# A change to a kernel

A Trainium2 kernel in raw Bass. Each change is traced through the code before it is run; then its result is given, and at the end why.

## The inputs

From the reference program:

~~~python
kernel_name = 'mk_audio_tower_d2_tok_audfeat1024_r4_3ebbc2'
~~~

The reference program's inputs, by name, type and shape:

~~~text
x: float32 [64, 375, 256]
L0_tok_conv_w: float32 [256, 256, 2]
L0_tok_conv_b: float32 [256]
L0_tok_ln_gamma: float32 [256]
L0_tok_ln_beta: float32 [256]
L0_attn_qkv_proj: float32 [768, 256]
L0_attn_qkv_bias: float32 [768]
L0_attn_out_proj: float32 [256, 256]
L0_attn_out_bias: float32 [256]
L0_ffn_w_gate: float32 [704, 256]
L0_ffn_w_up: float32 [704, 256]
L0_ffn_w_down: float32 [256, 704]
L1_attn_omega: float32 [64, 64]
L1_attn_wq: float32 [1024, 256]
L1_attn_wk: float32 [1024, 256]
L1_attn_wv: float32 [1024, 256]
L1_attn_wo: float32 [256, 1024]
L1_attn_bo: float32 [256]
L1_ffn_ln_gamma: float32 [256]
L1_ffn_ln_beta: float32 [256]
L1_ffn_fc1_q: int32 [256, 1024]
L1_ffn_fc1_scales: float32 [2, 1024]
L1_ffn_fc1_bias: float32 [1024]
L1_ffn_fc2_q: int32 [1024, 256]
L1_ffn_fc2_scales: float32 [8, 256]
L1_ffn_fc2_bias: float32 [256]
~~~

## The kernel

This version passes the check below. Parts that the changes do not touch are left out, as marked.

~~~python
import numpy as np
from contextlib import ExitStack
import concourse.bass as bass
from concourse import mybir
fp32 = mybir.dt.float32
fp32r = mybir.dt.float32r
int32 = mybir.dt.int32
ALU = mybir.AluOpType
ACT = mybir.ActivationFunctionType
AX = mybir.AxisListType
BATCH, SEQ, DM = 64, 375, 256
TOK = (SEQ + 1) // 2
EPS = 1e-5
KC = DM // 128
H0, D0 = 16, DM // 16
PAIRS = H0 // 2
SCALE0 = D0 ** -0.5
F0 = 704
GW = F0 // 2
BLOCK = 16
F0C = [(c * 128, min(128, F0 - c * 128)) for c in range((F0 + 127) // 128)]
WROWS = 88
VW = 2 * (D0 + 1)
MAGIC = 1.5 * 2.0 ** 22
EXPONENT = 0x7F800000
SLOPE = 2.0 ** 22 - 1.0
NUDGE = 1.0 + 2.0 ** -22
TILES = TOK // 2
H1, D1 = 16, 64
INNER = H1 * D1
CH = INNER // 128
F1 = 1024
FC = F1 // 128
GROUP = 128
SLOTS = BATCH // 2
HEAD = 128
TAIL = 64
OV = TOK - TAIL
# ... lines 39 to 45 stand in the diff
PAIR = 2 * 128
RING = 4
def wait_for(eng, sem, count, last, per=1):
    if isinstance(count, int):
        count = min(count, last)
        if count <= 0:
            return
    eng.wait_ge(sem, count * per)
class Steps:
    def __init__(self, eng, sem, tile, per):
        self.eng, self.sem, self.base, self.n, self.per = eng, sem, tile * per, 0, per
    def add(self, instruction):
        instruction.then_inc(self.sem, 1)
        self.n += 1
    def wait(self):
        self.eng.wait_ge(self.sem, self.base + self.n)
    def wait_alone(self, seen):
        self.wait()
        self.eng.sem_inc(seen, 1)
    def end(self):
        assert self.n == self.per, (self.n, self.per)
def blocks(ap):
    return ap.rearrange("p (b k) -> p b k", k=BLOCK)
SCALE_OPS, ROUND_OPS, ROUND2_OPS = 4, 4, 2
FP4_OPS = SCALE_OPS + 1 + ROUND_OPS + 1
def fp4_scales(dve, st, x, small, rows, width, gain=1.0):
    amax, scale, inv = (small[:rows, k, :width // BLOCK] for k in range(3))
    st.add(dve.tensor_reduce(amax, blocks(x), AX.X, ALU.max, apply_absolute_value=True))
    st.wait()
    st.add(dve.tensor_scalar(scale, amax, 1.0 / (6.0 * gain), 1e-12, ALU.mult, ALU.max))
    st.wait()
    st.add(dve.tensor_scalar(inv, scale, gain * NUDGE, None, ALU.mult))
    st.wait()
    st.add(dve.reciprocal(inv, inv))
def fp4_scaled(eng, out, x, small, k, rows, width):
    nb = width // BLOCK
    return eng.tensor_tensor(blocks(out), blocks(x),
                             small[:rows, k, :nb].unsqueeze(2).broadcast_to([rows, nb, BLOCK]), ALU.mult)
def fp4_round(dve, st, v, m, out):
    st.add(dve.tensor_scalar(m.bitcast(int32), v.bitcast(int32), EXPONENT, None, ALU.bitwise_and))
    st.wait()
    st.add(dve.tensor_scalar(m, m, 1.0, MAGIC, ALU.max, ALU.mult))
    st.wait()
    st.add(dve.tensor_tensor(v, v, m, ALU.add))
    st.wait()
    st.add(dve.tensor_tensor(out, v, m, ALU.subtract))
def fp4_round2(dve, st, v, m, out):
    st.add(dve.scalar_tensor_tensor(v, m, MAGIC, v, ALU.max, ALU.subtract))
    st.wait()
    st.add(dve.scalar_tensor_tensor(out, m, MAGIC, v, ALU.max, ALU.subtract))
def fp4_quantize(dve, st, x, small, m, rows, width):
    fp4_scales(dve, st, x, small, rows, width)
    st.wait()
    st.add(fp4_scaled(dve, x, x, small, 2, rows, width))
    st.wait()
    fp4_round(dve, st, x, m[:rows, :width], x)
    st.wait()
    st.add(fp4_scaled(dve, x, x, small, 1, rows, width))
def audio_tower(nc, x, conv_w, conv_b, tok_g, tok_b, qkv_w, q_b, k_b, v_b, out_w, out_b, gate_w, up_w,
                down_w, omega, wq, wk, wv, wo, bo, ln_g, ln_b, fc1_q, fc1_s, fc1_b, fc2_q, fc2_s, fc2_b, out):
    h2_dram = nc.dram_tensor("h2_scratch", (BATCH, TOK, DM), fp32, kind="Internal").ap()
    with ExitStack() as ctx:
        ident = ctx.enter_context(nc.sbuf_tensor("ident", [128, 128], fp32))
        eps = ctx.enter_context(nc.sbuf_tensor("eps", [128, 4], fp32))
        exponent = ctx.enter_context(nc.sbuf_tensor("exponent", [128, 4], fp32))
        w1_memory = ctx.enter_context(ExitStack())
        w1 = {n: w1_memory.enter_context(nc.sbuf_tensor(n, s, fp32, side="right")) for n, s in (
            ("wq_sb", [128, KC, INNER]), ("wk_sb", [128, KC, INNER]), ("wv_sb", [128, KC, INNER]),
            ("wo_sb", [128, CH, DM]))}
        w1_loaded = ctx.enter_context(nc.semaphore("w1_loaded"))
        layer0(nc, x, conv_w, conv_b, tok_g, tok_b, qkv_w, q_b, k_b, v_b, out_w, out_b, gate_w, up_w, down_w,
               h2_dram, ident, eps, exponent, w1, w1_loaded, wq, wk, wv, wo)
        layer1(nc, omega, bo, ln_g, ln_b, fc1_q, fc1_s, fc1_b, fc2_q, fc2_s, fc2_b, h2_dram, out, ident,
               eps, exponent, w1, w1_memory, w1_loaded)
def row_bc(ap, rows):
    return ap.rearrange("(a n) -> a n", a=1).broadcast_to([rows, ap.shape[0]])
def layer0(nc, x, conv_w, conv_b, tok_g, tok_b, qkv_w, q_b, k_b, v_b, out_w, out_b, gate_w, up_w, down_w,
           h2_dram, ident, eps, exponent, w1, w1_loaded, wq, wk, wv, wo):
    with ExitStack() as ctx:
        def sb(name, shape, dt=fp32):
            return ctx.enter_context(nc.sbuf_tensor(name, shape, dt))
        def sem(name):
            return ctx.enter_context(nc.semaphore(name))
# ... lines 129 to 171 left out
        wload, wconst, vones, wfold, vbias = (sem(n) for n in ("wload", "wconst", "vones", "wfold", "vbias"))
        wgate_loaded, wup_loaded, wdown_loaded = sem("wgate_loaded"), sem("wup_loaded"), sem("wdown_loaded")
        wquant, wtrans, wcopied = sem("wquant"), sem("wtrans"), sem("wcopied")
# ... lines 175 to 272 left out
        S = {n: sem(n) for n in (
# ... lines 274 to 284 left out
        def wait(eng, name, count, per=1):
# ... lines 286 to 307 left out
        with nc.Block() as block:
# ... lines 309 to 329 left out
            def _(pe):
# ... lines 331 to 357 left out
                def scores(t):
# ... lines 359 to 361 left out
                    for c in range(KC):
                        for r in range(2):
                            for n in range(2):
                                p = slice(64 * r, 64 * r + 64)
# ... lines 366 to 471 left out
            def _(act):
# ... lines 473 to 492 left out
                def v_copy(t, par):
                    wait(act, "v_done", t)
                    wait(act, "pv_done", t - 2)
                    for e in range(2):
                        p = slice(64 * e, 64 * e + 64)
# ... lines 498 to 673 left out
                        row_moments(n_st, 1)
                    if exists(t, 2):
                        row_statistics(h_st, 2, h1[par][:])
                    if exists(t, 0):
                        ln1_normalize(t)
                    if exists(t, 2):
                        row_moments(h_st, 2)
                        x_st = xq_normalize(t - 2, par)
                    if exists(t, 3):
                        glu(t - 3, 1)
                    if exists(t, 2):
                        xq_scales(t - 2, x_st)
                    if exists(t, 3):
                        hq_scales(t - 3)
                    if exists(t, 2):
                        xq_scaled(x_st)
                    if exists(t, 4):
                        h2_add(t - 4, par)
                    if exists(t, 2):
                        xq_round(t - 2, x_st)
                    if exists(t, 3):
                        hq_round(t - 3)
                slots(dve, slot)
            @block.gpsimd
            def _(pool):
                def rsqrt(t, k):
                    name = f"rs{k}"
                    pool.tensor_tensor(rstd[:, k, :], moments[:, k, 1:2], eps[:, 0:1], ALU.add).then_inc(S[name], 1)
                    pool.wait_ge(S[name], 2 * t + 1)
                    pool.tensor_tensor(rstd[:, k, :], rstd[:, k, :], exponent[:, 0:1], ALU.pow).then_inc(S[name], 1)
                def slot(t, par):
                    if exists(t, 4):
                        wait(pool, "hqb_step", t - 3, ROUND2_OPS)
                        fp4_scaled(pool, hq[:], hq[:], small, 1, 128, F0).then_inc(S["hq_ready"], 1)
                    if exists(t, 0):
                        wait(pool, "y_step", t + 1, YS)
                        rsqrt(t, 0)
                        wait(pool, "ln0", t + 1)
                        pool.tensor_tensor(h0[:], h0[:], tokg_bc[:], ALU.mult).then_inc(S["gb_step"], 1)
                        pool.wait_ge(S["gb_step"], 3 * t + 1)
                        pool.tensor_tensor(h0[:], h0[:], tokb_bc[:], ALU.add).then_inc(S["gb_step"], 1)
                        wait(pool, "st1", t + 1, ST1)
                        rsqrt(t, 1)
                    if exists(t, 2):
                        wait(pool, "h1_step", t - 1, H1S)
                        rsqrt(t - 2, 2)
                    if exists(t, 0):
                        pool.wait_ge(S["gb_step"], 3 * t + 2)
                        wait_step(pool, "h1_step", t - 2, H1S, 1)
                        pool.tensor_tensor(h0b[par][:], h0[:], outb_bc[:], ALU.add).then_inc(S["gb_step"], 1)
                    if exists(t, 3):
                        wait(pool, "hqa_step", t - 2, SCALE_OPS)
                        fp4_scaled(pool, hh[:], hh[:], small, 2, 128, F0).then_inc(S["hv_ready"], 1)
                    if exists(t, 2):
                        wait(pool, "xq_step", t - 1, XQ)
                        fp4_scaled(pool, xq[:], xq[:], small_x, 1, 128, DM).then_inc(S["xq_ready"], 1)
                slots(pool, slot)
def product3(pe, out, lhs, rhs, start, stop):
    pe.matmul(out, lhs[0], rhs[1], start=start, stop=False)
    pe.matmul(out, lhs[1], rhs[0], start=False, stop=False)
    return pe.matmul(out, lhs[0], rhs[0], start=False, stop=stop)
def layer1(nc, omega, bo, ln_g, ln_b, fc1_q, fc1_s, fc1_b, fc2_q, fc2_s, fc2_b, h2_dram, out, ident, eps, exponent,
           w1, w1_memory, w1_loaded):
    GCH = SLOTS * CH
    with ExitStack() as ctx:
        def sb(name, shape, dt=fp32):
            return ctx.enter_context(nc.sbuf_tensor(name, shape, dt))
        def split(name, shape):
            return sb(name + "_hi", shape, fp32r), sb(name + "_lo", shape, fp32r)
        def sem(name):
            return ctx.enter_context(nc.semaphore(name))
        wq, wk, wv = (split(n, [128, KC, INNER]) for n in ("wq", "wk", "wv"))
        wo = split("wo", [128, CH, DM])
        fc1_w = sb("fc1_w", [128, KC, F1], fp32r)
        fc2 = split("fc2", [128, FC, DM])
        om, norm2 = split("omega2", [128, 128]), sb("norm2", [128, 128], fp32r)
        mask = sb("mask", [128, ST])
        bo_bc, lng_bc, lnb_bc, fc2b_bc = (sb(n, [128, DM]) for n in ("bo_bc", "lng_bc", "lnb_bc", "fc2b_bc"))
        fc1b, fc1s = sb("fc1b", [128, FC]), sb("fc1s", [128, KC * FC])
        A, B, SC = (ctx.enter_context(nc.psum_tensor(n, [128, 2, 512], fp32)) for n in ("bA", "bB", "bS"))
# ... lines 754 to 759 stand in the diff
            q2 = tmp.enter_context(nc.sbuf_tensor("q2", [128, FC, DM], int32))
            w2 = tmp.enter_context(nc.sbuf_tensor("w2", [128, FC, DM], fp32))
            omega2 = tmp.enter_context(nc.sbuf_tensor("omega2", [128, 128], fp32))
            half = tmp.enter_context(nc.sbuf_tensor("half", [128, 128], fp32))
            with nc.Block() as block:
                @block.sync
                def _(sp):
                    sp.dma_start(q1[:], fc1_q.rearrange("(c p) n -> p c n", p=GROUP)).then_inc(q1_loaded, 16)
                    sp.dma_start(q2[:], fc2_q.rearrange("(c p) n -> p c n", p=GROUP)).then_inc(q2_loaded, 16)
                    sp.dma_start(w2[:].rearrange("p c n -> p (c n)"),
                                 row_bc(fc2_s.rearrange("c n -> (c n)"), 128)).then_inc(s2_loaded, 16)
                    for dst, src in ((bo_bc, bo), (lng_bc, ln_g), (lnb_bc, ln_b), (fc2b_bc, fc2_b)):
                        sp.dma_start(dst[:], row_bc(src, 128)).then_inc(cload, 16)
                    sp.dma_start(fc1b[:], fc1_b).then_inc(cload, 16)
                    sp.dma_start(fc1s[:], fc1_s).then_inc(cload, 16)
                    sp.wait_ge(cconst, 1)
                    for h in range(2):
                        p = slice(64 * h, 64 * h + 64)
                        sp.dma_start(omega2[p, p], omega).then_inc(cload, 16)
                @block.gpsimd
                def _(pool):
                    pool.memset(omega2[:], 0.0).then_inc(cconst, 1)
                    pool.memset(mask[:], 1.0 / D1).then_inc(cconst, 1)
                    pool.wait_ge(cconst, 2)
                    for i in range(2):
                        for o, n, first in ((HEADS[i], HEAD, 0), (TAILS[i], TAIL, OV)):
                            m = mask[:, o:o + n]
# ... lines 787 to 799 stand in the diff
                        act.activation(dst, src, ACT.Copy).then_inc(csplit, 1)
                    act.wait_ge(w1_loaded, 16 * 4)
                    for w, name in ((wq, "wq_sb"), (wk, "wk_sb"), (wv, "wv_sb"), (wo, "wo_sb")):
                        high(w[0][:], w1[name][:])
                    act.wait_ge(cload, 16 * 8)
                    high(om[0][:], omega2[:])
                    act.wait_ge(cstep, 3)
                    high(norm2[:], half[:])
                    act.wait_ge(cstep, 6)
                    high(fc2[0][:], w2[:])
                @block.vector
                def _(dve):
                    def low(dst, src, hi, n):
# ... lines 813 to 818 stand in the diff
                        dve.memset(half[p, p], -0.5).then_inc(cstep, 1)
                    dve.wait_ge(q1_loaded, 16)
                    dve.tensor_scalar(fc1_w[:], q1[:], -128.0, None, ALU.add).then_inc(cstep, 1)
                    dve.wait_ge(s2_loaded, 16)
                    dve.tensor_scalar(w2[:], w2[:], 0.25, None, ALU.mult).then_inc(cstep, 1)
                    dve.wait_ge(q2_loaded, 16)
                    dve.wait_ge(cstep, 5)
                    dve.scalar_tensor_tensor(w2[:], q2[:], -128.0, w2[:], ALU.add, ALU.mult).then_inc(cstep, 1)
                    dve.wait_ge(cload, 16 * 8)
                    dve.tensor_scalar(fc2b_bc[:], fc2b_bc[:], 0.5, None, ALU.mult).then_inc(cstep, 1)
                    for n, (w, name) in enumerate(((wq, "wq_sb"), (wk, "wk_sb"), (wv, "wv_sb"), (wo, "wo_sb"))):
                        low(w[1], w1[name][:], w[0], n + 1)
                    low(om[1], omega2[:], om[0], 5)
                    dve.wait_ge(cstep, 6)
                    low(fc2[1], w2[:], fc2[0], 7)
        w1_memory.close()
        hx, xn, x4 = sb("hx", [128, QT, DM]), sb("xn", [128, QT, DM]), sb("x4", [128, QT, DM])
        h3 = [sb(f"h3_{i}", [128, QT, DM]) for i in range(2)]
        res = [sb(f"res{i}", [128, QT, DM]) for i in range(2)]
        xT, hT = split("xT1", [128, KC, NT]), split("hT", [128, KC, NT])
        V = sb("V", [128, QT, H1 * VH])
        qk = split("qk", [128, 2, NT])
        sq, sqs = sb("sq", [128, 2, NT]), split("sqs", [128, 2, NT])
        phi = [sb(f"phi{i}", [128, 2, NT]) for i in range(2)]
        aT = [sb(f"aT{i}", [128, 2, ST]) for i in range(2)]
        den, att = sb("den", [128, QT, 2]), sb("att1", [128, QT, 2, D1])
        attT = split("attT1", [128, RING, NT])
        pre, tanh_y = ([sb(f"{n}{i}", [128, NT]) for i in range(2)] for n in ("pre", "tanh_y"))
        yT = split("yT", [128, RING, NT])
        stats, moments, rstd = sb("stats1", [128, 3, QT, 6]), sb("moments1", [128, 3, QT, 2]), sb("rstd1", [128, 3, QT])
        with nc.Block() as block:
            @block.gpsimd
            def _(pool):
                pool.memset(V[:], 1.0).then_inc(cconst, 1)
        S = {n: sem(n) for n in (
            "stats_seen", "scores_seen", "h2_loaded", "stat3", "rs3", "xn_ready", "h3_start", "xn_transposed", "xT_hi", "xT_lo",
            "v_done", "v_copied_dve", "v_copied_act", "qk_done", "qk_hi", "qk_lo", "sq_hi", "sq_lo", "proj_done",
            "phi_ready", "s_done", "aT_ready", "av_done", "att1_step", "att1_transposed", "attT_hi", "attT_lo",
            "wo_done", "h3_added", "stat4", "rs4", "x4_ready", "res_step", "stat5", "rs5", "h5_ready", "h5_gb",
            "hT_transposed", "hT_hi", "hT_lo", "fc1_done", "pre_step0", "pre_step1", "tanh_done", "y_ready", "y_hi",
            "y_lo", "fc2_done", "out_ready", "out_stored0", "out_stored1")}
        def has_slot(s):
            return not isinstance(s, int) or 0 <= s < SLOTS
        def has_chunk(g):
            return not isinstance(g, int) or 0 <= g < GCH
        def wait(eng, name, slot_count, per=1):
            wait_for(eng, S[name], slot_count, SLOTS, per)
        def wait_g(eng, name, chunk_count, per=1):
            wait_for(eng, S[name], chunk_count, GCH, per)
        def slots(eng, step):
            last = 3 + (SLOTS - 5) // 2 * 2
            def slot(s, par):
                for c in range(CH):
                    step(s, c, par)
            for s in range(-1, 3):
                slot(s, s % 2)
            with eng.Fori(3, last, 2) as s:
                slot(s, 1)
                slot(s + 1, 0)
            for s in range(last, SLOTS + 3):
                slot(s, s % 2)
        def places(s, par):
            p = [[None] * 3 for _ in range(CH)]
            for j in range(4):
                p[2 * j][0] = ("v", s, j)
                p[(2 * j + 7) % CH][0] = ("wo", s if j == 0 else s - 1, j, par if j == 0 else 1 - par)
            for f, (c, n) in enumerate(((2, 1), (2, 2), (3, 1), (4, 1), (4, 2), (5, 2), (6, 1), (7, 2))):
                p[c][n] = ("fc1", s - 2, f)
            p[3][2], p[5][1] = ("fc2", s - 2, 0, par), ("fc2", s - 2, 1, par)
            p[0][1], p[1][2] = ("fc2", s - 3, 2, 1 - par), ("fc2", s - 3, 3, 1 - par)
            p[1][1], p[7][1] = ("h5", s - 2), ("xn", s + 1)
            return p
        def run_place(table, s, c, n, par, lag=0):
            n = 3 * c + n - lag
            if n < 0:
                n, s, par = n + 3 * CH, s - 1, 1 - par
            piece = places(s, par)[n // 3][n % 3]
            if piece and piece[0] in table and has_slot(piece[1]):
                table[piece[0]](*piece[1:])
        def tiles_flat(q):
            return A_flat[:, DM * q:DM * (q + 1)]
        with nc.Block() as block:
            @block.sync
            def _(sp):
                def step(s, c, par):
                    if c == 1 and has_slot(s + 1):
                        wait(sp, "xn_ready", s + 1, QT)
                        wait(sp, "h3_start", s + 1)
                        sp.dma_start(hx[:, 0:2, :], h2_dram[bass.ds((s + 1) * 2, 2), 0:HEAD, :].rearrange("b t d -> t b d"))\
                            .then_inc(S["h2_loaded"], 16)
                        for i in range(2):
                            sp.dma_start(hx[64 * i:64 * i + 64, 2, :],
                                         h2_dram[bass.ds((s + 1) * 2 + i, 1), OV:TOK, :].rearrange("b t d -> (b t) d"))\
                                .then_inc(S["h2_loaded"], 16)
                    if c == 2 and has_slot(s - 3):
                        wait(sp, "out_ready", s - 2, 8)
                        r, stored = res[1 - par], S[f"out_stored{1 - par}"]
                        sp.dma_start(out[bass.ds((s - 3) * 2, 2), 0:HEAD, :].rearrange("b t d -> t b d"), r[:, 0:2, :])\
                            .then_inc(stored, 16)
                        for i in range(2):
                            sp.dma_start(out[bass.ds((s - 3) * 2 + i, 1), HEAD:TOK, :].rearrange("b t d -> (b t) d"),
                                         r[64 * i + HEAD - OV:64 * i + 64, 2, :]).then_inc(stored, 16)
                slots(sp, step)
                for par in range(2):
                    sp.wait_ge(S[f"out_stored{par}"], 48 * ((SLOTS + 1 - par) // 2))
            @block.tensor
            def _(pe):
                read = [[], []]
                def bank_free(i):
                    for name, count in read[i]:
                        pe.wait_ge(S[name], count)
                    read[i].clear()
                def c1_qk(s, c, g):
                    if c == 0:
                        wait(pe, "xT_hi", s + 1, KC)
                        wait(pe, "xT_lo", s + 1, KC)
                    for i, w in enumerate((wq, wk)):
                        bank_free(i)
                        for k in range(KC):
                            last = product3(pe, A[:, i, 0:NT], [x[:, k, 128 * c:128 * (c + 1)] for x in w],
                                            [x[:, k, :] for x in xT], k == 0, k == KC - 1)
                        last.then_inc(S["qk_done"], 1)
                        read[i].extend((("qk_hi", 4 * g + (3 + i)), ("qk_lo", 2 * g + (1 + i))))
                def c2_proj(g):
                    wait_g(pe, "qk_lo", g + 1, 2)
                    wait_g(pe, "sq_lo", g + 1)
                    wait_g(pe, "phi_ready", g)
                    for i in range(2):
                        o = B[:, i, 0:NT]
                        product3(pe, o, [x[:] for x in om], [x[:, i, :] for x in qk], True, False)
                        pe.matmul(o, norm2[:], sqs[1][:, i, :], start=False, stop=False)
                        last = pe.matmul(o, norm2[:], sqs[0][:, i, :], start=False, stop=True)
                    last.then_inc(S["proj_done"], 1)
                def c3_scores(g, b):
                    wait_g(pe, "phi_ready", g + 1)
                    wait_g(pe, "aT_ready", g)
                    pe.sem_inc(S["scores_seen"], 1)
                    for i in range(2):
                        q = slice(QC * i, QC * (i + 1))
                        for o in range(0, HEAD, 64):
                            k = slice(HEADS[i] + o, HEADS[i] + o + 64)
                            for h in range(2):
                                p = slice(64 * h, 64 * h + 64)
                                pe.matmul(SC[o:o + 64, h, q], phi[b][p, 1, k], phi[b][p, 0, q], start=True, stop=True)
                    for i in range(2):
# ... lines 964 to 970 stand in the diff
                    wait_g(pe, "aT_ready", g + 1)
                    wait_g(pe, "att1_step", g, 3)
                    if c % 2 == 0:
                        pe.wait_ge(S["v_copied_dve"], sg * 4 + (c // 2 + 1))
                        pe.wait_ge(S["v_copied_act"], sg * 4 + (c // 2 + 1))
                    for h in range(2):
                        v = slice((2 * c + h) * VH, (2 * c + h + 1) * VH)
                        def dst(q):
                            return slice((2 * q + h) * VH, (2 * q + h + 1) * VH)
                        for i in range(2):
                            for o in range(0, HEAD, 64):
                                pe.matmul(O[o:o + 64, dst(i)], aT[b][:, h, HEADS[i] + o:HEADS[i] + o + 64], V[:, i, v],
                                          start=True, stop=True)
                        for i in range(2):
                            p = slice(64 * i, 64 * i + 64)
                            pe.matmul(O[p, dst(2)], aT[b][:, h, TAILS[i]:TAILS[i] + TAIL], V[:, i, v],
# ... lines 987 to 993 stand in the diff
                    wait_g(pe, "attT_hi", g)
                    wait_g(pe, "attT_lo", g)
                    for q in range(QT):
                        last = pe.transpose(TR[:, 128 * q:128 * (q + 1)], att[:, q, :, :], ident[:])
                    last.then_inc(S["att1_transposed"], 1)
                def v_pair(s, j):
                    for q in range(QT):
                        if q % 2 == 0:
                            bank_free(q // 2)
                        for k in range(KC):
                            last = product3(pe, tiles_flat(q), [x[:, k, XROW[q]:XROW[q] + 128] for x in xT],
                                            [x[:, k, PAIR * j:PAIR * (j + 1)] for x in wv], k == 0, k == KC - 1)
                        if q >= 1:
                            last.then_inc(S["v_done"], 1)
                    read[0].append(("v_copied_act", s * 4 + (j + 1)))
                    read[1].append(("v_copied_dve", s * 4 + (j + 1)))
                def transpose_rows(src, done):
                    for k in range(KC):
                        bank_free(k)
                        for q in range(QT):
                            last = pe.transpose(A[:, k, 128 * q:128 * (q + 1)], src[:, q, 128 * k:128 * (k + 1)], ident[:])
                        last.then_inc(S[done], 1)
                def xn_transpose(s):
                    wait(pe, "xn_ready", s + 1, QT)
                    for k in range(KC):
                        bank_free(k)
                        for q in range(QT):
                            last = pe.transpose(A[:, k, XROW[q]:XROW[q] + 128], xn[:, q, 128 * k:128 * (k + 1)], ident[:])
                        last.then_inc(S["xn_transposed"], 1)
                    for k in range(KC):
                        read[k].extend((("xT_hi", s * 2 + (k + 1)), ("xT_lo", s * 2 + (k + 1))))
                def h5_transpose(s):
                    wait(pe, "h5_gb", s + 1, 2)
                    transpose_rows(x4, "hT_transposed")
                    for k in range(KC):
                        read[k].extend((("hT_hi", s * 2 + (k + 1)), ("hT_lo", s * 2 + (k + 1))))
                def fc1(s, f):
                    if f == 0:
                        wait(pe, "hT_hi", s + 1, KC)
                        wait(pe, "hT_lo", s + 1, KC)
                    for k in range(KC):
                        bank_free(k)
                        w = fc1_w[:, k, 128 * f:128 * (f + 1)]
                        pe.matmul(A[:, k, 0:NT], w, hT[1][:, k, :], start=True, stop=False)
                        pe.matmul(A[:, k, 0:NT], w, hT[0][:, k, :], start=False, stop=True).then_inc(S["fc1_done"], 1)
                        read[k].append((f"pre_step{f % 2}", s * 8 + (2 * (f // 2) + (1 + k))))
                def rows_product(s, lhs, w, j, done, added):
                    for q in range(QT):
                        if q % 2 == 0:
                            bank_free(q // 2)
                        for k in range(2):
                            last = product3(pe, tiles_flat(q), [x[:, (2 * j + k) % RING, 128 * q:128 * (q + 1)] for x in lhs],
                                            [x[:, 2 * j + k, :] for x in w], k == 0, k == 1)
                        if q >= 1:
                            last.then_inc(S[done], 1)
                    for i in range(2):
                        read[i].append((added, s * 8 + (2 * j + (1 + i))))
                def fc2_pair(s, j, par):
                    pe.wait_ge(S["y_hi"], s * FC + (2 * j + 2))
                    pe.wait_ge(S["y_lo"], s * FC + (2 * j + 2))
                    rows_product(s, yT, fc2, j, "fc2_done", "out_ready")
                def wo_pair(s, j, par):
                    pe.wait_ge(S["attT_hi"], s * CH + (2 * j + 2))
                    pe.wait_ge(S["attT_lo"], s * CH + (2 * j + 2))
                    rows_product(s, attT, wo, j, "wo_done", "h3_added")
                table = dict(v=v_pair, wo=wo_pair, fc1=fc1, fc2=fc2_pair, xn=xn_transpose, h5=h5_transpose)
                def step(s, c, par):
                    g, b = s * CH + c, c % 2
                    if not isinstance(s, int) and c == 0:
                        for k in range(2):
                            read[k] = [("pre_step1", (s - 3) * 8 + (7 + k))]
                    if has_chunk(g - 1):
                        c2_proj(g - 1)
                    if has_chunk(g):
                        c1_qk(s, c, g)
                    if has_chunk(g - 2):
                        c3_scores(g - 2, b)
                    run_place(table, s, c, 0, par)
                    if has_chunk(g - 4):
                        c5_transpose(g - 4)
# ... lines 1074 to 1079 left out
            def _(act):
# ... lines 1081 to 1092 left out
                def ec2(g, b):
                    wait_g(act, "proj_done", g + 1)
                    wait_g(act, "s_done", g - 1)
                    act.activation(phi[b][:], B[:, :, 0:NT], ACT.Exp).then_inc(S["phi_ready"], 1)
# ... lines 1097 to 1102 left out
                def v_pair(s, j):
                    act.wait_ge(S["v_done"], s * 8 + (2 * j + 1))
                    wait_g(act, "av_done", (s - 1) * CH + (2 * j + 2))
                    dst = V[:, 0:2, 4 * j * VH:4 * (j + 1) * VH].rearrange("p q (h d) -> p q h d", d=VH)[:, :, :, 0:D1]
# ... lines 1107 to 1153 left out
            def _(dve):
# ... lines 1155 to 1160 left out
                def ec3(g, b):
                    wait_g(dve, "s_done", g + 1)
                    wait_g(dve, "av_done", g - 1)
                    dve.tensor_tensor(aT[b][:], SC[:, :, 0:ST], mask[:].unsqueeze(1).broadcast_to([128, 2, ST]), ALU.mult)\
                        .then_inc(S["aT_ready"], 1)
                def ec4(g):
                    wait_g(dve, "av_done", g + 1)
                    st = Steps(dve, S["att1_step"], g, 3)
                    o = O[:, 0:2 * QT * VH].rearrange("p (q h d) -> p q h d", h=2, d=VH)
# ... lines 1170 to 1179 left out
                def v_pair(s, j):
                    dve.wait_ge(S["v_done"], s * 8 + (2 * j + 2))
                    wait_g(dve, "av_done", (s - 1) * CH + (2 * j + 2))
                    dst = V[:, 2, 4 * j * VH:4 * (j + 1) * VH].rearrange("p (h d) -> p h d", d=VH)[:, :, 0:D1]
# ... lines 1184 to 1193 left out
                def add_rows(s, j, dst, ready, added):
                    if j > 0:
                        dve.wait_ge(S[added], s * 8 + 2 * j)
                    for i, q in enumerate((slice(0, 2), slice(2, 3))):
# ... lines 1198 to 1356 left out
~~~

## The check

Each version is built for the chip and then run in the instruction-level simulator with its race detector on. The run must end, and the outputs must be finite and agree with the reference within bounds. A version can fail by a data race, a semaphore race, a deadlock, NaN or inf, wrong values, a read of memory that it has not written, or a refusal by the build. The simulator fills memory that was never written with NaN and refuses most reads of bytes that still belong to an earlier tile. The race detector takes semaphore waits and drains, with what follows from them, as order. Queue order serves between TensorE's matmuls and transposes, except in the row-tile case below; on another engine it does not order a compute instruction's write after an earlier compute instruction's read, whatever the distance. It also counts as data races, when nothing orders them, two engines on one PSUM bank and 32-partition quadrant, reads included; two matmuls from different row tiles of one tiling mode into one bank and quadrant; and two Pool instructions in which different Q7 cores both read or both write the same 16 partitions, the cores being counted from each operand's start partition. A wait on an engine's compute instruction covers its earlier compute instructions. Most reads of SBUF or PSUM bytes last written under another tensor's name are refused, padding included.

## Change 1, to the kernel above

~~~diff
--- before.py
+++ after.py
@@ -39,7 +39,7 @@
 QT = 3
 NT = QT * 128
 QC = HEAD + TAIL
-ST = 2 * QC + TAIL
+ST = 2 * QC + 2 * TAIL
 HEADS, TAILS = (0, HEAD + 2 * TAIL), (HEAD, HEAD + TAIL)
 XROW = (0, HEAD + 2 * TAIL, HEAD)
 VH = D1 + 1
@@ -754,6 +754,7 @@
         O, TR = (ctx.enter_context(nc.psum_tensor(n, [128, 512], fp32)) for n in ("bO", "bT"))
         A_flat = A[:].rearrange("p i n -> p (i n)")
         cload, cconst, cstep, csplit = sem("cload"), sem("cconst"), sem("cstep"), sem("csplit")
+        czero = sem("czero")
         q1_loaded, q2_loaded, s2_loaded = sem("q1_loaded"), sem("q2_loaded"), sem("s2_loaded")
         with ExitStack() as tmp:
             q1 = tmp.enter_context(nc.sbuf_tensor("q1", [128, KC, F1], int32))
@@ -787,13 +788,18 @@
                             pool.affine_select(out=m, in_=m, compare_op=ALU.is_ge, fill=0.0, base=first,
                                                pattern=[[1, n]], channel_multiplier=-1).then_inc(cconst, 1)
                     for i in range(2):
-                        m = mask[64 * i:64 * i + 64, 2 * QC:ST]
+                        m = mask[64 * i:64 * i + 64, 2 * QC + TAIL * (1 - i):2 * QC + TAIL * (2 - i)]
+                        pool.wait_ge(cconst, 6 + i)
+                        pool.memset(m, 0.0).then_inc(cconst, 1)
+                    pool.wait_ge(cconst, 8)
+                    for i in range(2):
+                        m = mask[64 * i:64 * i + 64, 2 * QC + TAIL * i:2 * QC + TAIL * (i + 1)]
                         pool.affine_select(out=m, in_=m, compare_op=ALU.is_ge, fill=0.0, base=0,
                                            pattern=[[1, TAIL]], channel_multiplier=-1).then_inc(cconst, 1)
-                        pool.wait_ge(cconst, 2 * i + 7)
+                        pool.wait_ge(cconst, 2 * i + 9)
                         pool.affine_select(out=m, in_=m, compare_op=ALU.is_ge, fill=0.0, base=OV - HEAD,
                                            pattern=[[0, TAIL]], channel_multiplier=1).then_inc(cconst, 1)
-                        pool.wait_ge(cconst, 2 * i + 8)
+                        pool.wait_ge(cconst, 2 * i + 10)
                 @block.scalar
                 def _(act):
                     def high(dst, src):
@@ -813,6 +819,9 @@
                         dve.wait_ge(csplit, n)
                         dve.tensor_tensor(dst[:], src, hi[:].bitcast(fp32), ALU.subtract).then_inc(cstep, 1)
                     dve.memset(half[:], 0.0).then_inc(cstep, 1)
+                    for i in range(2):
+                        off_diagonal = SC[64 * i:64 * i + 64, :, 2 * QC + TAIL * (1 - i):2 * QC + TAIL * (2 - i)]
+                        dve.memset(off_diagonal, 0.0).then_inc(czero, 1)
                     dve.wait_ge(cstep, 1)
                     for h in range(2):
                         p = slice(64 * h, 64 * h + 64)
@@ -964,7 +973,7 @@
                         tail = slice(TAILS[i], TAILS[i] + TAIL)
                         for h in range(2):
                             p = slice(64 * h, 64 * h + 64)
-                            last = pe.matmul(SC[64 * i:64 * i + 64, h, 2 * QC:ST], phi[b][p, 1, tail],
+                            last = pe.matmul(SC[64 * i:64 * i + 64, h, 2 * QC + TAIL * i:2 * QC + TAIL * (i + 1)], phi[b][p, 1, tail],
                                              phi[b][p, 0, tail], start=True, stop=True)
                     last.then_inc(S["s_done"], 1)
                 def c4_av(g, b, sg, c):
@@ -987,7 +996,8 @@
                                       start=True, stop=False)
                         for i in range(2):
                             p = slice(64 * i, 64 * i + 64)
-                            last = pe.matmul(O[p, dst(2)], aT[b][p, h, 2 * QC:ST], V[p, 2, v], start=False, stop=True)
+                            tails = slice(2 * QC + TAIL * i, 2 * QC + TAIL * (i + 1))
+                            last = pe.matmul(O[p, dst(2)], aT[b][:, h, tails], V[:, 2, v], start=False, stop=True)
                     last.then_inc(S["av_done"], 1)
                 def c5_transpose(g):
                     wait_g(pe, "att1_step", g + 1, 3)
~~~

### Trace

1. Hunks in order.
   - `ST` goes from 448 to 512; this touches `mask`, `aT0`/`aT1` and the read of `SC` in `ec3`.
   - A semaphore `czero` is added.
   - Pool: two new memsets on `mask` and shifted waits on `cconst`; the triangular tail selects move to columns 384+64i.
   - DVE: two memsets into PSUM `SC` that increment `czero`.
   - PE `c3_scores`: the tail output moves to columns 384+64i.
   - PE `c4_av`: the second tail matmul takes all 128 rows of `aT` and of `V[:, 2, v]`.

2. Geometry. QC = 192 and NT = 384. `SC` is `[128, 2, 512]` fp32, so each h has one 2 KiB bank, and ST = 512 fills it exactly. PSUM stays at A, B, SC with two banks each plus O and TR: eight banks. Head scores fill columns 0 to 383 on all partitions. Tail scores fill rows 0–63, columns 384–447 (i=0), and rows 64–127, columns 448–511 (i=1). The remainder is rows 0–63, columns 448–511, and rows 64–127, columns 384–447.

3. SBUF space. The growth is 256 B for `mask` plus 2 × 512 B for `aT`, 1280 B per partition.
   - Lasting layer1 part: ident/eps/exponent 544, weight splits 65536, fc1_w 8192, fc2 16384, om and norm2 1536, mask 2048, four broadcasts 4096, fc1b/fc1s 96: 98432 B.
   - Main-phase part: 9216 + 6144 + 6144 + 6144 + 6144 + 12480 + 6144 + 9216 + 6144 + 8192 + 1560 + 12288 + 6144 + 12288 + 324 = 108572 B.
   - Together 207004 B, against about 212992 B usable, which leaves nearly 6 KB.
   - In the set-up phase 98432 + 25600 + 32768 is 156800 B.

   Both fit.

4. Do the `cconst` counts line up? The `omega2` and `mask` memsets bring it to 2, and the four selects to 6. `pool.wait_ge(cconst, 6 + i)`: 6, memset gives 7; 7, memset gives 8. `wait_ge(cconst, 8)` is met. For i=0 the select gives 9, the wait is 2·0+9 = 9, the second select gives 10, the wait is 10. For i=1 they give 11, wait 11, 12, wait 12. Every wait needs exactly the increments before it, all from Pool, so none hangs and none is ambiguous. The printed wait by another engine is `sp.wait_ge(cconst, 1)`, which guards the first memset as before. The later `V` memset increments 12 to 13, and no printed line waits on that number.

5. Can the new Pool memsets race across Q7 cores? The operand `mask[64:128, 384:448]` starts at partition 64, so its cores are counted from there and differ from the cores of a 128-row operand on the same partitions. Before it stands the wait for 7, which covers the earlier full-height memset and selects. Before the i=1 select, also starting at 64, stands the wait for 10. Before the i=0 pair stand the waits for 6 and 8. Each change of core mapping has a completed wait in front.

6. Mask contents. Row block i, columns 2·QC + TAIL·(1−i): i=0 zeroes rows 0–63, columns 448–511; i=1 zeroes rows 64–127, columns 384–447. These are exactly the remainder of step 2. The selects then work on the diagonal blocks with the same `base`, `pattern` and multiplier as before, so the causal cut and the OV−HEAD = −4 row cut are unchanged. The set-up block ends before `ec3` starts in a later block.

7. Who writes the off-diagonal `SC` bytes before `ec3` reads 0:512? `off_diagonal = SC[64 * i:64 * i + 64, :, ...]` names rows 0–63 at 448–511 and rows 64–127 at 384–447, for both h. The DVE memset is fp32 into PSUM, which the Trainium skill's PSUM page allows VectorE. The tensor name is the same, so the bytes belong to `SC`. Nothing waits on `czero`; is an order missing? The memsets run in the set-up block and the matmuls and `ec3` in the main block, two blocks later, so the block boundaries order them. The printed engines of the set-up block include no PE or ACT access to `SC`.

8. The neighbouring DVE instructions: `half` memset, the two new memsets, then `wait_ge(cstep, 1)`. `cstep` is not incremented by the additions, so the 1, 3, 5, 6 thresholds keep their meaning. The two memsets write disjoint quadrants.

9. Do later `start=True` matmuls destroy the zeros? Every chunk issues such matmuls in the same bank and quadrants. The skill's PSUM page says `first_mm` clears the written bits over bank × quadrants and leaves the bytes not written by that matmul. The existing head scores already depend on this: the i=1 columns clear the bits of the i=0 columns before `ec3` reads both. So 0 stays in the remainder for chunk 0, a middle chunk and chunk 255, and 0 · 0 = 0 reaches `aT`. NaN does not enter.

10. Tail scores: `SC[64*i:..., h, 384+64i:448+64i]` has N = 64 and matches the `tail` operands. Row tile is h and bank is h, so two row tiles still never share a bank; i selects disjoint quadrants.

11. `c4_av`: `aT[b][:, h, tails]` is K=128, M=64; `V[:, 2, v]` is K=128, N=65; the output `O[p, dst(2)]` is 64 × 65. For i=0, rows 64–127 of columns 384–447 are zero, and for i=1 rows 0–63 of 448–511 are zero, so the product equals the former 64-row one. The other half of `V[:, 2]` must be finite: the DVE copy writes all 128 partitions after the ones memset, and `v_copied_dve` is awaited at even c for the pair of chunks. Both matmuls of a group now use all rows, so they sit in one row tile; the mixed 64-row form is gone.

12. Does the accumulation survive? For each h, the tail starts hit quadrants 0–1 (i=0) and 2–3 (i=1), then the two `start=False` matmuls follow in queue order with no start in between on those quadrants. Bits of columns `dst(2)` are set, so they add.

13. Reuse of buffers: `ec3` waits `av_done` for g−1 chunks before rewriting `aT[b]`, which covers the wider reads of chunk g−2. PE waits `aT_ready` before rewriting `SC`, which covers the wider read by DVE. `ec3` has one PSUM input and one SBUF input, which is legal.

14. Weighing. The riskiest new access is the read by `ec3` of the off-diagonal `SC` blocks, zeroed once; it closes by the set-up memset, the block boundary, and the fact that a start clears bits and not data. Left-out lines might use `ST` or `cconst`, but none printed suggests it. No fault was found, so the forecast is that the kernel passes.

Verdict before the run: it passes the check (chance of passing: 90 in 100).

### Result

The version passed the check. It also gave the right result on a Trainium2 chip.

## Why change 1 passed

A near version failed with a data race:

~~~text
RaceCondition: Serialization hazard (Pool instruction with Q7 core 4 writing SBUF partitions 64-79 then Pool instruction with Q7 core 0 writing SBUF partitions 64-79): the earlier instruction is Pool instruction #1149 and engine Pool is only synchronized with Pool instructions through #1145 when the current instruction issues; two Q7 cores both reading, or both writing, the same 16 SBUF partitions at the same time can corrupt data and hang the Pool engine (seen on trn2 hardware). Make the Pool engine wait for the earlier instruction's completion before it issues the current one.
Earlier instruction:
[cut]
~~~

From that version to this one:

~~~diff
--- before.py
+++ after.py
@@ -790,5 +790,7 @@
                     for i in range(2):
                         m = mask[64 * i:64 * i + 64, 2 * QC + TAIL * (1 - i):2 * QC + TAIL * (2 - i)]
+                        pool.wait_ge(cconst, 6 + i)
                         pool.memset(m, 0.0).then_inc(cconst, 1)
+                    pool.wait_ge(cconst, 8)
                     for i in range(2):
                         m = mask[64 * i:64 * i + 64, 2 * QC + TAIL * i:2 * QC + TAIL * (i + 1)]
~~~

The easiest place to break is the new zeroing of `mask` on Pool. The four earlier selects work on `mask[:, o:o + n]`, starting at partition 0, so core 4 writes partitions 64-79. The new memset for i=1 starts at partition 64, so by the message's rule core 0 writes those partitions. The columns differ, but the hazard counts partitions, and the skill's GPSIMD page says consecutive Pool instructions are no barrier between cores.

The near version lacks `pool.wait_ge(cconst, 6 + i)` and `pool.wait_ge(cconst, 8)`. Its message names core 4, then core 0, both writing 64-79, with Pool synchronized only through #1145. Core 4 on 64-79 means an operand that starts at partition 0 and reaches past 64; `pool.wait_ge(cconst, 2)` already covers the full-height memsets, so #1149 is a full-height select. Core 0 on 64-79 means an operand that starts at 64, and the first of these in the printed code is the i=1 memset. The text of both instructions is cut off. Here the wait for 6 covers all four selects and the wait for 7 also covers the i=0 memset.

On the PSUM side, `off_diagonal` is zeroed once in the set-up block. By the PSUM page a starting matmul clears written bits, not data, so the zeros last and the widened `aT[b][:, h, tails]` product adds nothing from the other half. The chip run gave the right result.

The trace in hindsight. The forecast was right. Step 5 decided it: it matched the start-64 cores against the full-height operands and closed them with the wait for 7, whose absence is the near version's fault. Steps 7 and 9 closed the PSUM zeros. The space sums (98432, 108572, 207004 B) and the `cconst` counts up to 12 recount correctly. Step 14 ranked the `SC` read as riskiest, while the run that failed did so on Pool. Step 14 also left open whether left-out lines use `ST` or `cconst`; the result settles that nothing there breaks this version.

To carry over. When a Pool instruction on a partition slice starting above 0 is added after full-height Pool writes to the same partitions, check that a wait on the earlier writes' completion stands between them, even if the columns are disjoint.
